# A change to a kernel

A Trainium2 kernel in raw Bass. Each change is traced through the code before it is run; then its result is given, and at the end why.

## The inputs

The reference program's inputs, by name, type and shape:

~~~text
x: float32 [12500, 256]
src: int32 [212500]
dst: int32 [212500]
edge_weight: float32 [212500]
L0_ffn_gamma: float32 [256]
L0_ffn_beta: float32 [256]
L0_ffn_Wr: float32 [256, 8]
L0_ffn_br: float32 [8]
L0_ffn_W1: float32 [8, 256, 512]
L0_ffn_b1: float32 [8, 512]
L0_ffn_W2: float32 [8, 512, 256]
L0_ffn_b2: float32 [8, 256]
~~~

## The kernel

This version passes the check below. Parts that the changes do not touch are left out, as marked.

~~~python
import numpy as np
import concourse.bass as bass
from concourse import mybir
from contextlib import ExitStack
F32 = mybir.dt.float32
F32R = mybir.dt.float32r
BF16 = mybir.dt.bfloat16
I32 = mybir.dt.int32
U32 = mybir.dt.uint32
ALU = mybir.AluOpType
ACT = mybir.ActivationFunctionType
AX = mybir.AxisListType
P = 128
N, D = 12500, 256
NEDGE = 212500
E, H = 8, 512
EPS = 1e-5
KD, KH = D // P, H // P
# ... lines 19 to 23 left out
G = 7
TILES = -(-N // P)
GROUPS = TILES // G
LAST = N - (TILES - 1) * P
CAP = (TILES + 1) * P
NT = 204
SPARE = NT - 2 * N // P
# ... lines 31 to 42 stand in the diff
def used(g, s):
    return G * g + max(s - 1, 0)
# ... lines 45 to 52 stand in the diff
        self.engine, self.sem, self.start, self.n = engine, sem, start, 0
    def did(self, ins):
        ins.then_inc(self.sem, 1)
        self.n += 1
    def wait(self, apart=None):
        self.engine.wait_ge(self.sem, self.start + self.n)
        if apart is not None:
            self.engine.sem_inc(apart, 1)
    def then(self, ins):
        self.did(ins)
        self.wait()
def build(nc, x, src, dst, edge_weight, gamma, beta, Wr, br, W1, b1, W2, b2, out):
    ctx = ExitStack()
    with ctx:
        def sb(name, shape, dt):
            return ctx.enter_context(nc.sbuf_tensor(name, shape, dt))
# ... lines 69 to 76 stand in the diff
        w2l = sb("w2l", [P, E, KH, D], F32R)
        b1p = sb("b1p", [P, H], BF16)
        b2p = sb("b2p", [P, D], BF16)
        pick_e = sb("pick_e", [P, E, P], BF16)
        XG = G * D
        arena_x = sb("arena_x", [P, 3 * XG], F32)
        xg = [arena_x[:, b * XG:(b + 1) * XG].rearrange("p (s d) -> p s d", s=G) for b in range(2)]
        xn = arena_x[:, 2 * XG:3 * XG].rearrange("p (s d) -> p s d", s=G)
# ... lines 85 to 92 left out
        arena_z = sb("arena_z", [P, 2 * G * ROW], F32)
        ECT = EBLK * EROWS
        keyT = arena_z[:, 0:ECT]
        diag_key = arena_z[:, ECT:ECT + PICK * P].rearrange("p (j n) -> p j n", j=PICK)
        zg = [arena_z[:, b * G * ROW:(b + 1) * G * ROW].rearrange("p (s d) -> p s d", s=G) for b in range(2)]
        arena_s = sb("arena_s", [P, 2 * ECT], F32)
        score = arena_s[:, 0:ECT]
        junk = arena_s[:, ECT:2 * ECT]
        edge_no = junk.bitcast(I32)
        raw = [arena_x[0:EROWS, 0:ECOLS], arena_x[0:EROWS, ECOLS:2 * ECOLS]]
        key_raw = raw[0]
# ... lines 104 to 109 stand in the diff
        zin = [arena_s[:, 4 * D + i * ROW:4 * D + (i + 1) * ROW] for i in range(ZB)]
        EO = 4 * D + ZB * ROW
        hact = arena_s[:, EO:EO + H]
        ysb = [arena_s[:, EO + H + i * D:EO + H + (i + 1) * D] for i in range(2)]
        table = sb("table", [P, KD, D], F32)
        ident = sb("ident", [P, P], F32)
        ones = sb("ones", [P, P], F32)
        onesb = sb("onesb", [P, P], BF16)
        before = sb("before", [P, P], BF16)
# ... lines 119 to 126 left out
        wrg = sb("wrg", [P, KD, E], F32)
# ... lines 128 to 146 left out
        bn6 = sb("bn6", [P, 2, G, 6], F32)
        mv = sb("mv", [P, 2, G, 2], F32)
# ... lines 149 to 155 stand in the diff
        oh = sb("oh", [P, 2, G, E], F32)
        best = sb("best", [P, 2, G], F32)
        which = sb("which", [P, 2, G], F32)
# ... lines 159 to 178 left out
        filler = sb("filler", [P, ROW], F32)
# ... lines 180 to 183 left out
        second = [sb(f"second{i}", [P, 1], F32) for i in range(2)]
        ywt = [sb(f"ywt{i}", [P, 1], F32) for i in range(2)]
        yid = [sb(f"yid{i}", [P, 1], U32) for i in range(2)]
        psum = ctx.enter_context(nc.psum_tensor("psum", [P, 8, 512], F32))
        bank = [psum[:, i, :] for i in range(8)]
        s_const = sem("s_const")
        const_step = sem("const_step")
        dve_passed = sem("dve_passed")
        pool_passed = sem("pool_passed")
# ... lines 193 to 218 left out
        bias_in = sem("bias_in")
        lbias_mm = sem("lbias_mm")
        lbias_ready = sem("lbias_ready")
# ... lines 222 to 230 stand in the diff
        g_ready = sem("g_ready")
        g_added = sem("g_added")
        z_ready = sem("z_ready")
        zT_mm = sem("zT_mm")
        zT_ready = sem("zT_ready")
        logits_ready = sem("logits_ready")
# ... lines 237 to 242 left out
        sent = [sem(f"sent{i}") for i in range(2)]
# ... lines 244 to 246 left out
        filled = sem("filled")
# ... lines 248 to 256 left out
        hh_ready = sem("hh_ready")
        hl_ready = sem("hl_ready")
# ... lines 259 to 276 stand in the diff
            for i, a in enumerate((src, dst)):
                sp.dma_start(raw[i].bitcast(a.dtype), a.rearrange("(p c) -> p c", p=EROWS)).then_inc(raw_in, 16)
# ... lines 279 to 286 left out
            def load_w1(e):
                for k in range(KD):
                    wait_from(sp, w_read, 2 * e - 1 + k)
                    wait_from(sp, w_high, 4 * e - 2 + 2 * k)
                    sp.dma_start(stage[k], W1[bass.ds(e, 1), k * P:(k + 1) * P, :].rearrange("a p h -> p (a h)")).then_inc(stage_in[k], 16)
# ... lines 292 to 294 left out
            with sp.Fori(0, E) as e:
                for k in range(2):
# ... lines 297 to 300 left out
                    sp.dma_start(stage[k].rearrange("p (k d) -> p k d", k=2),
                                 W2[bass.ds(e, 1), 2 * k * P:2 * (k + 1) * P, :].rearrange("a (k p) d -> p (a k) d", p=P)).then_inc(stage_in[k], 16)
            def load_x(g, b, full=True):
                if full:
                    sp.dma_start(xg[b][:, :, :], x_tiled[:, bass.ds(g * G, G), :]).then_inc(x_in[b], 16)
# ... lines 306 to 316 stand in the diff
            sp.wait_ge(table_ready, 1)
            load_x(1, 1)
            sp.wait_ge(bias_split, 1)
            sp.wait_ge(b_zeroed, 1)
            for q in range(3):
                sp.dma_start(b1p[q * E:(q + 1) * E, :], bpart[:, q, 0:H]).then_inc(bias_in, 16)
# ... lines 323 to 344 stand in the diff
                r = sp.value_load(tile_i[0:1, 1, bass.ds(4 * i + u, 1)], min_val=0, max_val=SLOTS - P)
                sp.dma_start(zin[u % ZB][:, :], slots[bass.ds(r, P), :]).then_inc(z_in[u % ZB], 16)
            sp.wait_ge(bias_in, 6 * 16)
            for u in range(ZB):
                load_z(0, u)
            with sp.Fori(1, NT // ZB) as i:
                for u in range(ZB):
# ... lines 352 to 375 stand in the diff
            pool.memset(before[:, :], 1.0).then_inc(s_const, 1)
            pool.wait_ge(s_const, 3)
            pool.affine_select(out=ident[:, :], in_=ident[:, :], compare_op=ALU.not_equal, fill=1.0,
                               base=0, pattern=[[-1, P]], channel_multiplier=1)
            pool.affine_select(out=before[:, :], in_=before[:, :], compare_op=ALU.is_gt, fill=0.0,
                               base=0, pattern=[[1, P]], channel_multiplier=-1)
# ... lines 382 to 386 left out
            for q in range(3):
                pool.affine_select(out=pick_e[:, :, :], in_=pick_e[:, :, :], compare_op=ALU.not_equal, fill=1.0,
                                   base=-q * E, pattern=[[-1, E], [0, P]], channel_multiplier=1).then_inc(const_step, 1)
# ... lines 390 to 399 left out
            pool.iota(tok[:, :], pattern=[[P, G]], base=0, channel_multiplier=1, allow_small_or_imprecise_dtypes=True).then_inc(s_const, 1)
# ... lines 401 to 405 left out
            def fetch(r):
                wait_apart(pool, wanted_ready, r + 1, pool_passed)
                for j in range(PICK):
                    pool.indirect_dma_start(pw[:, j:j + 1], None, edge_weight.rearrange("(n a) -> n a", a=1),
                                            bass.IndirectOffsetOnAxis(ap=wanted[:, j:j + 1], axis=0)).then_inc(weights_in, 16)
# ... lines 411 to 425 left out
            def send(g, b, full=True):
                wait_apart(pool, routed, g + 1, pool_passed)
                for s in range(G):
                    n = P if full or s < G - 1 else LAST
                    for k in range(2):
                        pool.indirect_dma_start(slots[:, :], bass.IndirectOffsetOnAxis(ap=pos[b][0:n, k, s:s + 1], axis=0),
                                                zg[b][0:n, s, :], None).then_inc(sent[b], 16)
            with pool.Fori(0, GROUPS // 2 - 1) as i:
                for u in range(2):
# ... lines 435 to 445 stand in the diff
                return bank[b][:, 0:n]
            pe.wait_ge(s_const, 4)
            pe.wait_ge(keys_ready, 1)
            for i in range(EBLK):
                m = P if i < EBLK - 1 else ELAST
                nc.tensor.transpose(bank[i // 4][0:m, (i % 4) * P:(i % 4) * P + EROWS],
                                    key_raw[:, i * P:i * P + m], ident[0:EROWS, 0:EROWS]).then_inc(block_turned, 1)
            pe.wait_ge(block_out, 4)
            pe.wait_ge(n_edge_ready, 1)
            nc.tensor.transpose(bank[5][0:1, 0:P], n_edge[:, :], ident[:, :]).then_inc(n_edge_turned, 1)
            pe.wait_ge(wrg_ready, 1)
            for k in range(KD):
                last = nc.tensor.matmul(bank[6][:, 0:E], betb[:, k, :], wr[:, k, :], start=(k == 0), stop=(k == KD - 1))
            last.then_inc(lbias_mm, 1)
            for e in range(E):
                for k in range(KD):
                    pe.wait_ge(stage_in[k], 16 * e + 16)
                    nc.tensor.matmul(bank[7][0:E, :], bet_e[:, k, e, :], stage[k], start=(e + k == 0),
                                     stop=(e == E - 1 and k == KD - 1)).then_inc(w_read, 1)
            pe.wait_ge(n_max_ready, 1)
            most = pe.value_load(n_max[0:1, 0:1], min_val=0, max_val=ECT)
            def picks(r):
                pe.wait_ge(diag_ready, r + 1)
                for q in range(2):
                    nc.tensor.matmul(bank[q], ones[:, :], diag_key[:, 4 * q:4 * q + 4, :].rearrange("p j n -> p (j n)"), start=True, stop=True)
                    last = nc.tensor.matmul(bank[2 + q], ones[:, :], diag_no[:, 4 * q:4 * q + 4, :].rearrange("p j n -> p (j n)"), start=True, stop=True)
                last.then_inc(rows_ready, 1)
                for j in range(PICK):
                    pe.wait_ge(hot_ready, PICK * r + j + 1)
                    for m in range(KD):
                        last = nc.tensor.matmul(bank[4 * (1 - j % 2) + m], hot_s[j % 2][:, m * P:(m + 1) * P],
                                                hot_d[j % 2].rearrange("p a n -> p (a n)"), start=True, stop=True)
                    last.then_inc(new_ready, 1)
# ... lines 479 to 483 left out
            def turn_x(g, s):
                c = G * g + s
                pe.wait_ge(xn_ready, c + 1)
                for k in range(KD):
                    last = nc.tensor.transpose(bank[s % 2][:, k * P:(k + 1) * P], xn[:, s, k * P:(k + 1) * P], ident[:, :])
                last.then_inc(xT_mm, 1)
            def edge_product(g, s):
                c = G * g + s
                pe.wait_ge(xT_ready, c + 1)
                wait_from(pe, g_added, used(g, s))
                for k in range(KD):
# ... lines 495 to 539 stand in the diff
            pe.wait_ge(tables_ready, 1)
            pe.wait_ge(w_low, 4 * E)
            pe.wait_ge(bias_in, 6 * 16)
            def turn_z(i, u):
                pe.wait_ge(z_in[u % ZB], 16 * (i + u // ZB) + 16)
                wait_from(pe, xl_ready, 4 * i + u - 1)
                for k in range(KD):
                    last = nc.tensor.transpose(bank[u % 2][:, k * P:(k + 1) * P], zin[u % ZB][:, k * P:(k + 1) * P], ident[:, :])
                last.then_inc(zx_mm, 1)
            def up(i, u):
# ... lines 550 to 555 left out
                for k in range(KD):
                    for xs, ws in ((xh, w1h), (xh, w1l), (xl, w1h)):
                        last = nc.tensor.matmul(o, xs[b][:, k * P:(k + 1) * P], ws[:, bass.ds(e, 1), k, :].rearrange("p a h -> p (a h)"),
                                                start=False, stop=(k == KD - 1 and xs is xl))
                last.then_inc(h_mm, 1)
            def turn_h(i, u):
# ... lines 562 to 564 left out
                for k in range(KH):
                    last = nc.tensor.transpose(bank[4 + b][:, k * P:(k + 1) * P], hact[:, k * P:(k + 1) * P], ident[:, :])
                last.then_inc(hT_mm, 1)
            def down(i, u):
# ... lines 569 to 574 left out
                for k in range(KH):
                    for hs, ws in ((hh, w2h), (hh, w2l), (hl, w2h)):
                        last = nc.tensor.matmul(o, hs[:, k * P:(k + 1) * P], ws[:, bass.ds(e, 1), k, :].rearrange("p a h -> p (a h)"),
# ... lines 578 to 601 left out
        def _(dve):
# ... lines 603 to 632 left out
            def pick_round(r, start):
# ... lines 634 to 671 left out
                for j in range(PICK):
# ... lines 673 to 677 left out
                    t.wait(apart=dve_passed)
# ... lines 679 to 688 left out
            v.tensor_tensor(lbias[:, :], bank[6][:, 0:E], brb[:, :], ALU.add).then_inc(lbias_ready, 1)
# ... lines 690 to 692 left out
            for q in range(3):
                t.did(v.tensor_copy(bpart[:, q, 0:H], b1row[:, :]))
                last = v.tensor_copy(bpart[:, q, H:H + D], b2row[:, :])
                if q < 2:
                    t.then(last)
                    t.did(v.tensor_tensor(b1row[:, :], b1row[:, :], bpart[:, q, 0:H], ALU.subtract))
                    t.then(v.tensor_tensor(b2row[:, :], b2row[:, :], bpart[:, q, H:H + D], ALU.subtract))
            last.then_inc(bias_split, 1)
            def over_tiles(a):
# ... lines 702 to 731 stand in the diff
                t.did(v.tensor_tensor(lg[:, :, :], bank[6][:, 0:G * E].rearrange("p (s e) -> p s e", s=G), over_tiles(lbias[:, :]), ALU.add))
                yield
                for k, l in ((0, lg), (1, lg2)):
                    t.wait()
                    t.did(v.tensor_reduce(best[:, k, :], l[:, :, :], AX.X, ALU.max))
                    yield
                    t.wait()
                    t.did(v.tensor_tensor(tmp8[:, :, :], l[:, :, :], over_experts(best[:, k, :]), ALU.is_equal))
                    yield
                    t.wait()
                    t.did(v.tensor_tensor(tmp8[:, :, :], tmp8[:, :, :], over_tiles(first_e[:, :]), ALU.mult))
                    yield
                    t.wait()
                    t.did(v.tensor_reduce(which[:, k, :], tmp8[:, :, :], AX.X, ALU.max))
                    yield
                    t.wait()
                    t.did(v.tensor_tensor(oh[:, k, :, :], over_tiles(first_e[:, :]), over_experts(which[:, k, :]), ALU.is_equal))
                    yield
                    if k == 0:
                        t.wait()
                        t.did(v.scalar_tensor_tensor(out=lg2[:, :, :], in0=oh[:, 0, :, :], scalar=-3.0e38, in1=lg[:, :, :], op0=ALU.mult, op1=ALU.add))
                        yield
                v.tensor_tensor(gap[:, :], best[:, 1, :], best[:, 0, :], ALU.subtract).then_inc(gap_ready, 1)
                t.wait()
# ... lines 756 to 770 left out
                t.wait()
# ... lines 772 to 778 left out
                t.wait()
# ... lines 780 to 782 left out
                t.wait()
                t.did(v.tensor_copy(zg[b][:, :, D + 2], wtop[:, :]))
                t.did(v.tensor_tensor(wsec[:, :], egap[:, :], wtop[:, :], ALU.mult))
                with nc.allow_low_precision(reason="summed in float32, whole numbers below 2^24"):
                    t.did(v.tensor_reduce(pos[b][:, 0, :], tmp8[:, :, :], AX.X, ALU.add))
                yield
                t.wait()
                t.did(v.tensor_tensor(zg[b][:, :, D + 3], wsec[:, :], wtop[:, :], ALU.subtract))
                t.did(v.tensor_tensor(tmp8[:, :, :], oh[:, 1, :, :], rank[:, :, :], ALU.mult))
                yield
                t.wait()
                with nc.allow_low_precision(reason="summed in float32, whole numbers below 2^24"):
# ... lines 795 to 848 stand in the diff
                    group(2 * i + u, u)
            group(GROUPS - 2, 0, loads=2)
            group(GROUPS - 1, 1, last=True)
            for _ in route(GROUPS - 1, 1, full=False):
                pass
            t = Steps(dve, count_step, 0)
            dve.wait_ge(count_mm, 1)
            t.then(v.tensor_copy(cnt[:, :], bank[6][:, 0:E]))
# ... lines 857 to 863 left out
            for e in range(E):
                t.did(v.scalar_tensor_tensor(out=tile_e[:, :], in0=iota_d[:, 0:NT], scalar=ends[:, e:e + 1], in1=tile_e[:, :], op0=ALU.is_ge, op1=ALU.add))
                t.then(v.tensor_scalar(tmp_t[:, :], iota_d[:, 0:NT], ends[:, e:e + 1], jump[:, e:e + 1], ALU.is_ge, ALU.mult))
                t.then(v.tensor_tensor(tile_row[:, :], tile_row[:, :], tmp_t[:, :], ALU.add))
            v.tensor_scalar(tile_i[:, 0, :], tile_e[0:1, :], float(E - 1), None, ALU.min)
            v.tensor_copy(tile_i[:, 1, :], tile_row[0:1, :]).then_inc(tables_ready, 1)
            def meta(i, u):
                j, b = 4 * i + u, u % 2
                z = zin[u % ZB]
                dve.wait_ge(z_in[u % ZB], 16 * (i + u // ZB) + 16)
                wait_from(dve, y_ready[b], 2 * i + u // 2)
# ... lines 875 to 881 stand in the diff
                b = u % 2
                dve.wait_ge(xh_ready, 4 * i + u + 1)
                v.tensor_tensor(xl[b][:, :], bank[b][:, 0:D], xh[b][:, :].bitcast(F32), ALU.subtract).then_inc(xl_ready, 1)
            def h_low(i, u):
                dve.wait_ge(hh_ready, 4 * i + u + 1)
                v.tensor_tensor(hl[:, :], bank[4 + u % 2][:, :], hh[:, :].bitcast(F32), ALU.subtract).then_inc(hl_ready, 1)
# ... lines 888 to 897 left out
            with dve.Fori(1, NT // 4 - 1) as i:
                for u in range(4):
                    tile_step(i, u)
            last_i = NT // 4 - 1
            tile_step(last_i, 0)
# ... lines 903 to 917 stand in the diff
                return nc.scalar.activation(out_, in_, ACT.Copy)
            act.wait_ge(s_const, 4)
            tv = keyT.rearrange("p (b r) -> p b r", b=EBLK)
            for q in range(4):
                hi = min(4 * q + 4, EBLK)
                act.wait_ge(block_turned, hi)
                full = hi - 4 * q - (1 if q == 3 else 0)
# ... lines 925 to 930 left out
            def high1(e):
                for k in range(KD):
                    act.wait_ge(stage_in[k], 16 * e + 16)
                    nc.scalar.activation(w1h[:, bass.ds(e, 1), k, :].rearrange("p a h -> p (a h)"), stage[k], ACT.Copy,
                                         scale=gam[:, k:k + 1]).then_inc(w_high, 1)
                    wait_from(act, w_low, 2 * e - 1 + k)
                    nc.scalar.activation(scaled[k], stage[k], ACT.Copy, scale=gam[:, k:k + 1]).then_inc(w_high, 1)
            high1(0)
            with act.Fori(1, E) as e:
                high1(e)
            with act.Fori(0, E) as e:
                for k in range(2):
                    act.wait_ge(stage_in[k], 16 * e + 16 * E + 16)
                    copy(w2h[:, bass.ds(e, 1), 2 * k:2 * k + 2, :].rearrange("p a k d -> p (a k d)"), stage[k]).then_inc(w_high, 1)
# ... lines 945 to 980 stand in the diff
                act.wait_ge(zx_mm, j + 1)
                wait_from(act, h_mm, j - 1)
                copy(xh[b][:, :], bank[b][:, 0:D]).then_inc(xh_ready, 1)
            def gelu(i, u):
# ... lines 985 to 987 left out
                nc.scalar.activation(hact[:, :], bank[2 + b][:, :], ACT.Gelu).then_inc(h_ready, 1)
            def h_high(i, u):
# ... lines 990 to 992 left out
                copy(hh[:, :], bank[4 + b][:, :]).then_inc(hh_ready, 1)
            def y_scale(i, u):
# ... lines 995 to 997 left out
                wait_from(act, y_out[b], 32 * i + 16 * (u // 2))
                nc.scalar.activation(ysb[b][:, :], bank[6 + b][:, 0:D], ACT.Copy, scale=ywt[b][:, :]).then_inc(y_ready[b], 1)
# ... lines 1000 to 1010 left out
            with act.Fori(1, NT // 4 - 1) as i:
                for u in range(4):
                    tile_step(i, u)
            last_i = NT // 4 - 1
            tile_step(last_i, 0)
            tile_step(last_i, 1)
            gelu(last_i, 3)
# ... lines 1018 to 1032 stand in the diff
    import concourse.bacc as bacc
    from concourse.bass_utils import run_bass_kernel_spmd
    nc = bacc.Bacc("TRN2", target_bir_lowering=False, num_devices=1)
    arrays, args = {}, []
    for name in _INS:
# ... lines 1038 to 1044 stand in the diff
~~~

## The check

Each version is built for the chip and then run in the instruction-level simulator with its race detector on. The run must end, and the outputs must be finite and agree with the reference within bounds. A version can fail by a data race, a semaphore race, a deadlock, NaN or inf, wrong values, a read of memory that it has not written, or a refusal by the build. The simulator fills memory that was never written with NaN and refuses most reads of bytes that still belong to an earlier tile.

## Change 1, to the kernel above

~~~diff
--- before.py
+++ after.py
@@ -31,12 +31,8 @@
 SLOTS = E * CAP + SPARE * P
 META = 4
 ROW = D + META
-NOWHERE = 1.0e6
-FLAT = N * D // P
-CC = 1000
-PIECES = FLAT // CC
+OUT_ROWS = N + P
 ZB = 4
-CB = 3
 def wait_from(engine, sem, value):
     if not isinstance(value, int) or value > 0:
         engine.wait_ge(sem, value)
@@ -45,8 +41,8 @@
 def wait_apart(engine, sem, value, apart):
     engine.wait_ge(sem, value)
     engine.sem_inc(apart, 1)
-STATS_FIRST = 26
-STATS_STEPS = 41
+X_STEPS = 26
+STATS_STEPS = 26
 ROUTE_STEPS = 32
 class Steps:
     def __init__(self, engine, sem, start):
@@ -69,8 +65,6 @@
         def sem(name):
             return ctx.enter_context(nc.semaphore(name))
         slots = nc.dram_tensor("slots", [SLOTS, ROW], F32, kind="Internal").ap()
-        x1_dram = nc.dram_tensor("x1_dram", [N, D], F32, kind="Internal").ap()
-        y_dram = nc.dram_tensor("y_dram", [2 * N, D], F32, kind="Internal").ap()
         w1h = sb("w1h", [P, E, KD, H], F32R)
         w1l = sb("w1l", [P, E, KD, H], F32R)
         w2h = sb("w2h", [P, E, KH, D], F32R)
@@ -104,6 +98,7 @@
         diag_no = junk[:, 0:PICK * P].rearrange("p (j n) -> p j n", j=PICK)
         xT = [arena_s[:, i * D:(i + 1) * D] for i in range(2)]
         zT = [arena_s[:, (2 + i) * D:(3 + i) * D] for i in range(2)]
+        x1g = arena_s[:, 4 * D:4 * D + XG].rearrange("p (s d) -> p s d", s=G)
         bpart = arena_s[0:E, 9 * D:9 * D + 3 * (H + D) // 2].bitcast(BF16).rearrange("e (q n) -> e q n", q=3)
         tile_row = arena_s[:, 0:NT]
         tmp_t = arena_s[:, NT:2 * NT]
@@ -149,7 +144,7 @@
         var_u = sb("var_u", [P, 2, G], F32)
         rs_a = sb("rs_a", [P, 2, G], F32)
         rs = sb("rs", [P, 2, G], F32)
-        shift = sb("shift", [P, G], F32)
+        shift = sb("shift", [P, 2, G], F32)
         lg = sb("lg", [P, G, E], F32)
         lg2 = sb("lg2", [P, G, E], F32)
         tmp8 = sb("tmp8", [P, G, E], F32)
@@ -222,9 +217,11 @@
         wrg_ready = sem("wrg_ready")
         scratch_ready = sem("scratch_ready")
         x_in = [sem(f"x_in{i}") for i in range(2)]
-        x1_out = [sem(f"x1_out{i}") for i in range(2)]
+        x1_out = sem("x1_out")
         stats_step = sem("stats_step")
-        scale_ready = sem("scale_ready")
+        x_step = sem("x_step")
+        x_scale_ready = sem("x_scale_ready")
+        z_scale_ready = sem("z_scale_ready")
         xn_ready = sem("xn_ready")
         xT_mm = sem("xT_mm")
         xT_ready = sem("xT_ready")
@@ -259,18 +256,8 @@
         y_mm = sem("y_mm")
         y_ready = [sem(f"y_ready{i}") for i in range(2)]
         y_out = [sem(f"y_out{i}") for i in range(2)]
-        c_in = [sem(f"c_in{i}") for i in range(CB)]
-        c_step = sem("c_step")
-        c_ready = sem("c_ready")
-        c_out = [sem(f"c_out{i}") for i in range(CB)]
         x_tiled = x[0:(TILES - 1) * P, :].rearrange("(n p) d -> p n d", p=P)
-        x1_tiled = x1_dram[0:(TILES - 1) * P, :].rearrange("(n p) d -> p n d", p=P)
-        c_x = [arena_x[:, i * CC:(i + 1) * CC] for i in range(CB)]
-        c_a = [arena_z[:, i * CC:(i + 1) * CC] for i in range(CB)]
-        c_b = [arena_s[:, i * CC:(i + 1) * CC] for i in range(CB)]
-        x1_flat = x1_dram.rearrange("n d -> (n d)").rearrange("(p c) -> p c", p=P)
-        y_flat = [y_dram[k * N:(k + 1) * N, :].rearrange("n d -> (n d)").rearrange("(p c) -> p c", p=P) for k in range(2)]
-        out_flat = out.rearrange("n d -> (n d)").rearrange("(p c) -> p c", p=P)
+        out_tiled = out[0:(TILES - 1) * P, :].rearrange("(n p) d -> p n d", p=P)
         block = ctx.enter_context(nc.Block())
         @block.sync
         def _(sp):
@@ -306,11 +293,9 @@
                 else:
                     sp.dma_start(xg[b][:, 0:G - 1, :], x_tiled[:, g * G:g * G + G - 1, :]).then_inc(x_in[b], 16)
                     sp.dma_start(xg[b][0:LAST, G - 1, :], x[(TILES - 1) * P:N, :]).then_inc(x_in[b], 16)
-            def turn_over(g, b, i, full=True):
+            def turn_over(g, b, full=True):
                 sp.wait_ge(g_added, G * (g + 1))
-                sp.dma_start(x1_tiled[:, bass.ds(g * G, G), :], xg[b][:, :, :]).then_inc(x1_out[b], 16)
-                sp.wait_ge(x1_out[b], 16 * (i + 1))
-                sp.wait_ge(z_ready, G * (g + 1))
+                sp.dma_start(out_tiled[:, bass.ds(g * G, G), :], x1g[:, :, :]).then_inc(x1_out, 16)
                 load_x(g + 2, b, full)
             sp.wait_ge(w_low, 4 * E)
             load_x(0, 0)
@@ -323,22 +308,23 @@
                 sp.dma_start(b2p[q * E:(q + 1) * E, :], bpart[:, q, H:H + D]).then_inc(bias_in, 16)
             with sp.Fori(0, GROUPS // 2 - 2) as i:
                 for u in range(2):
-                    turn_over(2 * i + u, u, i)
-            turn_over(GROUPS - 4, 0, GROUPS // 2 - 2)
-            turn_over(GROUPS - 3, 1, GROUPS // 2 - 2, full=False)
+                    turn_over(2 * i + u, u)
+            turn_over(GROUPS - 4, 0)
+            turn_over(GROUPS - 3, 1, full=False)
             sp.wait_ge(g_added, G * (GROUPS - 1))
-            sp.dma_start(x1_tiled[:, (GROUPS - 2) * G:(GROUPS - 1) * G, :], xg[0][:, :, :]).then_inc(x1_out[0], 16)
+            sp.dma_start(out_tiled[:, (GROUPS - 2) * G:(GROUPS - 1) * G, :], x1g[:, :, :]).then_inc(x1_out, 16)
             sp.wait_ge(g_added, G * GROUPS)
-            sp.dma_start(x1_tiled[:, (GROUPS - 1) * G:TILES - 1, :], xg[1][:, 0:G - 1, :]).then_inc(x1_out[1], 16)
-            sp.dma_start(x1_dram[(TILES - 1) * P:N, :], xg[1][0:LAST, G - 1, :]).then_inc(x1_out[1], 16)
-            sp.wait_ge(s_const, 1)
+            sp.dma_start(out_tiled[:, (GROUPS - 1) * G:TILES - 1, :], x1g[:, 0:G - 1, :]).then_inc(x1_out, 16)
+            sp.dma_start(out[(TILES - 1) * P:N, :], x1g[0:LAST, G - 1, :]).then_inc(x1_out, 16)
+            sp.wait_ge(s_const, 4)
+            sp.dma_start(out[N:OUT_ROWS, :], filler[:, 0:D]).then_inc(filled, 16)
             sp.dma_start(slots[E * CAP:SLOTS, :].rearrange("(n p) d -> p n d", p=P),
                          filler[:, :].unsqueeze(1).to_broadcast([P, SPARE, ROW])).then_inc(filled, 16)
             sp.wait_ge(tables_ready, 1)
             for e in range(E):
                 r = sp.value_load(tail_i[0:1, e:e + 1], min_val=0, max_val=E * CAP)
                 sp.dma_start(slots[bass.ds(r, P), :], filler[:, :]).then_inc(filled, 16)
-            sp.wait_ge(filled, 16 * (E + 1))
+            sp.wait_ge(filled, 16 * (E + 2))
             for b in range(2):
                 sp.wait_ge(sent[b], 16 * 2 * G * GROUPS // 2)
             def load_z(i, u):
@@ -352,24 +338,11 @@
                     sp.wait_ge(zx_mm, ZB * i + u - 3)
                     sp.wait_ge(meta_ready, ZB * i + u - 3)
                     load_z(i, u)
-            for q in range(2):
-                sp.wait_ge(y_out[q], 16 * NT // 2)
-                sp.wait_ge(x1_out[q], 16 * GROUPS // 2 + 16 * q)
-            def load_piece(k, b, i):
-                wait_from(sp, c_out[b], 16 * i)
-                for buf, flat in ((c_x, x1_flat), (c_a, y_flat[0]), (c_b, y_flat[1])):
-                    sp.dma_start(buf[b], flat[:, bass.ds(k * CC, CC)]).then_inc(c_in[b], 16)
-            for b in range(CB):
-                load_piece(b, b, 0)
-            with sp.Fori(1, PIECES // CB) as i:
-                for b in range(CB):
-                    load_piece(CB * i + b, b, i)
-            load_piece(PIECES - 1, 0, PIECES // CB)
         @block.gpsimd
         def _(pool):
             pool.memset(filler[:, 0:D], 0.0)
-            pool.memset(filler[:, D + 1:ROW], 0.0)
-            pool.memset(filler[:, D:D + 1], NOWHERE).then_inc(s_const, 1)
+            pool.memset(filler[:, D + 1:ROW], 0.0).then_inc(s_const, 1)
+            pool.iota(filler[:, D:D + 1], pattern=[[0, 1]], base=N, channel_multiplier=1, allow_small_or_imprecise_dtypes=True)
             pool.memset(ident[:, :], 0.0).then_inc(s_const, 1)
             pool.memset(onesb[:, :], 1.0)
             pool.memset(pick_e[:, :, :], 0.0)
@@ -435,11 +408,23 @@
                     send(2 * i + u, u)
             send(GROUPS - 2, 0)
             send(GROUPS - 1, 1, full=False)
-            with pool.Fori(0, NT // 2) as i:
+            def scatter_add(i, u):
+                wait_apart(pool, y_ready[u], i + 1, pool_passed)
+                if isinstance(i, int):
+                    wait_from(pool, y_out[1 - u], 16 * (i + u))
+                else:
+                    wait_apart(pool, y_out[1 - u], 16 * (i + u), pool_passed)
+                pool.indirect_dma_start(out[:, :], bass.IndirectOffsetOnAxis(ap=yid[u][:, 0:1], axis=0),
+                                        ysb[u][:, :], None, compute_op=ALU.add).then_inc(y_out[u], 16)
+            pool.wait_ge(x1_out, 16 * (GROUPS + 1))
+            pool.wait_ge(filled, 16 * (E + 2))
+            for u in range(2):
+                scatter_add(0, u)
+            with pool.Fori(1, NT // 2) as i:
                 for u in range(2):
-                    wait_apart(pool, y_ready[u], i + 1, pool_passed)
-                    pool.indirect_dma_start(y_dram[:, :], bass.IndirectOffsetOnAxis(ap=yid[u][:, 0:1], axis=0),
-                                            ysb[u][:, :], None, bounds_check=2 * N - 1, oob_is_err=False).then_inc(y_out[u], 16)
+                    scatter_add(i, u)
+            for u in range(2):
+                pool.wait_ge(y_out[u], 16 * NT // 2)
         @block.tensor
         def _(pe):
             def wide(b, n):
@@ -495,45 +480,54 @@
                     last = nc.tensor.matmul(bank[2 + s % 2][:, 0:D], xT[s % 2][:, k * P:(k + 1) * P], table[:, k, :],
                                             start=(k == 0), stop=(k == KD - 1))
                 last.then_inc(g_ready, 1)
-            def edges(g):
-                for s in range(G):
-                    turn_x(g, s)
-                    if s > 0:
-                        edge_product(g, s - 1)
-                edge_product(g, G - 1)
-            def router(g, b):
-                def logits(s):
-                    pe.wait_ge(zT_ready, G * g + s + 1)
-                    for k in range(KD):
-                        last = nc.tensor.matmul(bank[6][:, s * E:(s + 1) * E], zT[s % 2][:, k * P:(k + 1) * P], wrg[:, k, :],
-                                                start=(k == 0), stop=(k == KD - 1))
-                    last.then_inc(logits_ready, 1)
-                for s in range(G):
-                    pe.wait_ge(z_ready, G * g + s + 1)
-                    for k in range(KD):
-                        last = nc.tensor.transpose(bank[4 + s % 2][:, k * P:(k + 1) * P], zg[b][:, s, k * P:(k + 1) * P], ident[:, :])
-                    last.then_inc(zT_mm, 1)
-                    if s > 0:
-                        logits(s - 1)
-                logits(G - 1)
+            def turn_z(g, s, b):
+                pe.wait_ge(z_ready, G * g + s + 1)
+                for k in range(KD):
+                    last = nc.tensor.transpose(bank[4 + s % 2][:, k * P:(k + 1) * P], zg[b][:, s, k * P:(k + 1) * P], ident[:, :])
+                last.then_inc(zT_mm, 1)
+            def logits(g, s):
+                pe.wait_ge(zT_ready, G * g + s + 1)
+                for k in range(KD):
+                    last = nc.tensor.matmul(bank[6][:, s * E:(s + 1) * E], zT[s % 2][:, k * P:(k + 1) * P], wrg[:, k, :],
+                                            start=(k == 0), stop=(k == KD - 1))
+                last.then_inc(logits_ready, 1)
             def ranks(g):
                 pe.wait_ge(chosen_ready, g + 1)
                 nc.tensor.matmul(bank[7][:, 0:G * E], before[:, :], chosen[:, :, :].rearrange("p s e -> p (s e)"), start=True, stop=False)
                 nc.tensor.matmul(bank[7][:, 0:G * E], onesb[:, :], earlier[:, :, :].rearrange("p s e -> p (s e)"),
                                  start=False, stop=True).then_inc(rank_ready, 1)
-            def group(g, b):
-                edges(g)
-                if not (isinstance(g, int) and g == 0):
-                    ranks(g - 1)
-                router(g, b)
+            def group(g, b, x_side=True, z_side=True, older=True):
+                if x_side:
+                    turn_x(g, 0)
+                    turn_x(g, 1)
+                    edge_product(g, 0)
+                    turn_x(g, 2)
+                    edge_product(g, 1)
+                if z_side:
+                    turn_z(g - 1, 0, 1 - b)
+                    turn_z(g - 1, 1, 1 - b)
+                    logits(g - 1, 0)
+                if older:
+                    ranks(g - 2)
+                for s in range(2, G):
+                    if x_side:
+                        edge_product(g, s)
+                        if s + 1 < G:
+                            turn_x(g, s + 1)
+                    if z_side:
+                        turn_z(g - 1, s, 1 - b)
+                        logits(g - 1, s - 1)
+                if z_side:
+                    logits(g - 1, G - 1)
             pe.wait_ge(table_ready, 1)
             pe.wait_ge(lbias_ready, 1)
             pe.wait_ge(bias_split, 1)
-            for g in range(2):
-                group(g, g)
+            group(0, 0, z_side=False, older=False)
+            group(1, 1, older=False)
             with pe.Fori(1, GROUPS // 2) as i:
                 for u in range(2):
                     group(2 * i + u, u)
+            group(GROUPS, 0, x_side=False)
             ranks(GROUPS - 1)
             pe.wait_ge(routed, GROUPS)
             nc.tensor.matmul(bank[6][:, 0:E], onesb[:, :], total[:, :], start=True, stop=True).then_inc(count_mm, 1)
@@ -702,30 +696,44 @@
                 return a.unsqueeze(1).to_broadcast([P, G, E])
             def over_experts(a):
                 return a.unsqueeze(2).to_broadcast([P, G, E])
-            def rsqrt(t, a, fill):
+            def rsqrt(t, a):
                 u, w, r = var_u[:, a, :], rs_a[:, a, :], rs[:, a, :]
                 t.wait()
                 t.did(v.tensor_scalar(w.bitcast(I32), u.bitcast(I32), 1, None, ALU.arith_shift_right))
-                fill()
+                yield
                 t.wait()
                 t.did(v.tensor_scalar(r.bitcast(I32), w.bitcast(I32), -1.0, float(0x5f3759df), ALU.mult, ALU.add))
+                yield
                 for _ in range(3):
-                    fill()
                     t.wait()
                     t.did(v.tensor_tensor(w, r, r, ALU.mult))
-                    fill()
+                    yield
                     t.wait()
                     t.did(v.scalar_tensor_tensor(out=w, in0=w, scalar=-0.5, in1=u, op0=ALU.mult, op1=ALU.mult))
-                    fill()
+                    yield
                     t.wait()
                     t.did(v.scalar_tensor_tensor(out=r, in0=w, scalar=1.5, in1=r, op0=ALU.add, op1=ALU.mult))
-            def x_scales(t, g):
-                t.wait()
-                v.scalar_tensor_tensor(out=shift[:, :], in0=mv[:, 1, :, 0], scalar=-1.0, in1=rs[:, 1, :], op0=ALU.mult, op1=ALU.mult).then_inc(scale_ready, 1)
-            def x_stats(t, g, b, loads=1):
+                    yield
+            def shifts(a, ready):
+                v.scalar_tensor_tensor(out=shift[:, a, :], in0=mv[:, a, :, 0], scalar=-1.0, in1=rs[:, a, :], op0=ALU.mult, op1=ALU.mult).then_inc(ready, 1)
+            def x_scales(g, b, loads=1):
+                t = Steps(dve, x_step, X_STEPS * g)
                 dve.wait_ge(x_in[b], 8 * (g - b) + 16 * loads)
                 for s in range(G):
                     t.did(v.bn_stats(bn6[:, 1, s, :], xg[b][:, s, :]))
+                    yield
+                t.wait(apart=dve_passed)
+                for s in range(G):
+                    t.did(v.bn_aggr(mv[:, 1, s, :], bn6[:, 1, s, :]))
+                    yield
+                t.wait()
+                t.did(v.tensor_scalar(var_u[:, 1, :], mv[:, 1, :, 1], 1.0, EPS, ALU.mult, ALU.add))
+                yield
+                for _ in rsqrt(t, 1):
+                    yield
+                t.wait()
+                shifts(1, x_scale_ready)
+                assert t.n == X_STEPS, t.n
             def route(g, b, full=True):
                 t = Steps(dve, route_step, ROUTE_STEPS * g)
                 dve.wait_ge(logits_ready, G * g + G)
@@ -795,54 +803,47 @@
                     v.tensor_reduce(pos[b][:, 1, :], tmp8[:, :, :], AX.X, ALU.add).then_inc(routed, 1)
                 assert t.n == ROUTE_STEPS or not full, t.n
             def group(g, b, first=False, last=False, loads=1):
-                t = Steps(dve, stats_step, STATS_STEPS * g + STATS_FIRST)
+                t = Steps(dve, stats_step, STATS_STEPS * g)
+                scales = iter(()) if last else x_scales(g + 1, 1 - b, loads)
                 router = iter(()) if first else route(g - 1, 1 - b)
-                def fill():
-                    next(router, None)
+                def fill(steps):
+                    next(steps, None)
+                if not first:
+                    dve.wait_ge(x1_out, 16 * g)
                 for s in range(G):
-                    fill()
+                    fill(scales)
                     dve.wait_ge(g_ready, G * g + s + 1)
-                    v.tensor_tensor(xg[b][:, s, :], bank[2 + s % 2][:, 0:D], xg[b][:, s, :], ALU.add).then_inc(g_added, 1)
-                    fill()
+                    v.tensor_tensor(x1g[:, s, :], bank[2 + s % 2][:, 0:D], xg[b][:, s, :], ALU.add).then_inc(g_added, 1)
+                    fill(scales)
+                    fill(scales)
                     if s > 0:
                         dve.wait_ge(g_added, G * g + s)
-                        t.did(v.bn_stats(bn6[:, 0, s - 1, :], xg[b][:, s - 1, :]))
-                        fill()
+                        t.did(v.bn_stats(bn6[:, 0, s - 1, :], x1g[:, s - 1, :]))
+                        fill(scales)
+                for _ in scales:
+                    pass
                 dve.wait_ge(g_added, G * g + G)
-                t.did(v.bn_stats(bn6[:, 0, G - 1, :], xg[b][:, G - 1, :]))
-                if not last:
-                    x_stats(t, g + 1, 1 - b, loads)
+                t.did(v.bn_stats(bn6[:, 0, G - 1, :], x1g[:, G - 1, :]))
+                fill(router)
+                fill(router)
                 t.wait(apart=dve_passed)
-                for a in range(1 if last else 2):
-                    for s in range(G):
-                        t.did(v.bn_aggr(mv[:, a, s, :], bn6[:, a, s, :]))
+                for s in range(G):
+                    t.did(v.bn_aggr(mv[:, 0, s, :], bn6[:, 0, s, :]))
+                fill(router)
                 t.wait()
                 t.did(v.tensor_scalar(var_u[:, 0, :], mv[:, 0, :, 1], 1.0 + EPS, EPS * EPS, ALU.mult, ALU.add))
-                if not last:
-                    t.did(v.tensor_scalar(var_u[:, 1, :], mv[:, 1, :, 1], 1.0, EPS, ALU.mult, ALU.add))
-                rsqrt(t, slice(0, 1 if last else 2), fill)
-                if not last:
-                    x_scales(t, g + 1)
-                else:
-                    t.wait()
-                wait_from(dve, sent[b], 16 * G * (g - b))
-                for s in range(G):
-                    v.tensor_scalar(zg[b][:, s, 0:D], xg[b][:, s, :], mv[:, 0, s, 0:1], rs[:, 0, s:s + 1], ALU.subtract, ALU.mult).then_inc(z_ready, 1)
+                fill(router)
+                for _ in rsqrt(t, 0):
+                    fill(router)
+                t.wait()
+                shifts(0, z_scale_ready)
                 for _ in router:
                     pass
-                return t.n
-            t = Steps(dve, stats_step, 0)
-            x_stats(t, 0, 0)
-            t.wait()
-            for s in range(G):
-                t.did(v.bn_aggr(mv[:, 1, s, :], bn6[:, 1, s, :]))
-            t.wait()
-            t.did(v.tensor_scalar(var_u[:, 1, :], mv[:, 1, :, 1], 1.0, EPS, ALU.mult, ALU.add))
-            rsqrt(t, slice(1, 2), lambda: None)
-            x_scales(t, 0)
-            assert t.n == STATS_FIRST, t.n
-            n = group(0, 0, first=True)
-            assert n == STATS_STEPS, n
+                assert t.n == STATS_STEPS, t.n
+            dve.wait_ge(bias_in, 6 * 16)
+            for _ in x_scales(0, 0):
+                pass
+            group(0, 0, first=True)
             group(1, 1)
             with dve.Fori(1, GROUPS // 2 - 1) as i:
                 for u in range(2):
@@ -875,7 +876,7 @@
                 wait_from(dve, y_out[b], 32 * i + 16 * (u // 2))
                 v.tensor_scalar(second[b][:, :], z[:, D + 1:D + 2], tile_e[:, bass.ds(j, 1)], None, ALU.not_equal).then_inc(meta_step, 1)
                 dve.wait_ge(meta_step, j + 1)
-                v.scalar_tensor_tensor(out=yid[b][:, :], in0=second[b][:, :], scalar=float(N), in1=z[:, D:D + 1], op0=ALU.mult, op1=ALU.add)
+                v.tensor_copy(yid[b][:, :], z[:, D:D + 1])
                 v.scalar_tensor_tensor(out=ywt[b][:, :], in0=second[b][:, :], scalar=z[:, D + 3:D + 4], in1=z[:, D + 2:D + 3],
                                        op0=ALU.mult, op1=ALU.add).then_inc(meta_ready, 1)
             def x_low(i, u):
@@ -903,15 +904,6 @@
             tile_step(last_i, 1)
             meta(last_i, 3)
             h_low(last_i, 3)
-            def add_piece(k, b, i, t):
-                dve.wait_ge(c_in[b], 48 * i + 48)
-                t.then(v.tensor_tensor(c_a[b], c_a[b], c_b[b], ALU.add))
-                v.tensor_tensor(c_x[b], c_a[b], c_x[b], ALU.add).then_inc(c_ready, 1)
-            with dve.Fori(0, PIECES // CB) as i:
-                t = Steps(dve, c_step, CB * i)
-                for b in range(CB):
-                    add_piece(CB * i + b, b, i, t)
-            add_piece(PIECES - 1, 0, PIECES // CB, Steps(dve, c_step, PIECES - 1))
         @block.scalar
         def _(act):
             def copy(out_, in_):
@@ -945,36 +937,58 @@
             def x_norm(g, s, b):
                 wait_from(act, xT_mm, G * (g - 1) + s + 1)
                 nc.scalar.activation(xn[:, s, :], xg[b][:, s, :], ACT.Identity, scale=rs[:, 1, s:s + 1],
-                                     bias=shift[:, s:s + 1]).then_inc(xn_ready, 1)
+                                     bias=shift[:, 1, s:s + 1]).then_inc(xn_ready, 1)
+            def z_norm(g, s, b):
+                nc.scalar.activation(zg[b][:, s, 0:D], x1g[:, s, :], ACT.Identity, scale=rs[:, 0, s:s + 1],
+                                     bias=shift[:, 0, s:s + 1]).then_inc(z_ready, 1)
             def x_copy(g, s):
                 act.wait_ge(xT_mm, G * g + s + 1)
                 wait_from(act, g_ready, used(g, s))
                 copy(xT[s % 2], bank[s % 2][:, 0:D]).then_inc(xT_ready, 1)
-            def z_copies(g):
-                for s in range(G):
-                    act.wait_ge(zT_mm, G * g + s + 1)
-                    wait_from(act, logits_ready, used(g, s))
-                    copy(zT[s % 2], bank[4 + s % 2][:, 0:D]).then_inc(zT_ready, 1)
-            def group(g, b):
-                act.wait_ge(scale_ready, g + 1)
-                x_norm(g, 0, b)
-                if not (isinstance(g, int) and g == 0):
-                    z_copies(g - 1)
-                for s in range(1, G):
-                    x_norm(g, s, b)
-                    x_copy(g, s - 1)
-                x_copy(g, G - 1)
-                if not (isinstance(g, int) and g == 0):
-                    exp_gap(g - 1)
+            def z_copy(g, s):
+                act.wait_ge(zT_mm, G * g + s + 1)
+                wait_from(act, logits_ready, used(g, s))
+                copy(zT[s % 2], bank[4 + s % 2][:, 0:D]).then_inc(zT_ready, 1)
+            def group(g, b, x_side=True, z_side=True, older=True):
+                if x_side:
+                    act.wait_ge(x_scale_ready, g + 1)
+                    x_norm(g, 0, b)
+                    x_norm(g, 1, b)
+                    x_copy(g, 0)
+                    x_norm(g, 2, b)
+                    x_copy(g, 1)
+                    for s in range(3, G):
+                        x_norm(g, s, b)
+                if z_side:
+                    act.wait_ge(z_scale_ready, g)
+                    wait_from(act, sent[1 - b], 16 * G * (g - 1 - (1 - b)))
+                    z_norm(g - 1, 0, 1 - b)
+                    z_norm(g - 1, 1, 1 - b)
+                if older:
+                    exp_gap(g - 2)
+                if z_side:
+                    z_copy(g - 1, 0)
+                    z_norm(g - 1, 2, 1 - b)
+                    z_copy(g - 1, 1)
+                    z_norm(g - 1, 3, 1 - b)
+                for s in range(2, G):
+                    if x_side:
+                        x_copy(g, s)
+                    if z_side:
+                        if s + 2 < G:
+                            z_norm(g - 1, s + 2, 1 - b)
+                        z_copy(g - 1, s)
             def exp_gap(g):
                 act.wait_ge(gap_ready, g + 1)
                 nc.scalar.activation(egap[:, :], gap[:, :], ACT.Exp).then_inc(egap_ready, 1)
-            for g in range(2):
-                group(g, g)
-            with act.Fori(1, GROUPS // 2) as i:
+            group(0, 0, z_side=False, older=False)
+            group(1, 1, older=False)
+            group(2, 0)
+            group(3, 1)
+            with act.Fori(2, GROUPS // 2) as i:
                 for u in range(2):
                     group(2 * i + u, u)
-            z_copies(GROUPS - 1)
+            group(GROUPS, 0, x_side=False)
             exp_gap(GROUPS - 1)
             def x_high(i, u):
                 j, b = 4 * i + u, u % 2
@@ -1018,15 +1032,6 @@
             y_scale(last_i, 2)
             h_high(last_i, 3)
             y_scale(last_i, 3)
-            with act.Fori(0, PIECES // CB) as i:
-                for b in range(CB):
-                    k = CB * i + b
-                    act.wait_ge(c_ready, k + 1)
-                    act.dma_start(out_flat[:, bass.ds(k * CC, CC)], c_x[b]).then_inc(c_out[b], 16)
-            act.wait_ge(c_ready, PIECES)
-            act.dma_start(out_flat[:, (PIECES - 1) * CC:PIECES * CC], c_x[0]).then_inc(c_out[0], 16)
-            for b in range(CB):
-                act.wait_ge(c_out[b], 16 * (PIECES // CB) + 16 * (b == 0))
 _INS = ['x', 'src', 'dst', 'edge_weight', 'L0_ffn_gamma', 'L0_ffn_beta', 'L0_ffn_Wr', 'L0_ffn_br', 'L0_ffn_W1', 'L0_ffn_b1',
         'L0_ffn_W2', 'L0_ffn_b2']
 def kernel(**inputs):
@@ -1038,7 +1043,7 @@
         a = np.ascontiguousarray(inputs[name])
         arrays[f"in_{name}_dram"] = a
         args.append(nc.dram_tensor(f"in_{name}_dram", a.shape, mybir.dt.from_np(a.dtype), kind="ExternalInput").ap())
-    args.append(nc.dram_tensor("out_0_dram", (N, D), F32, kind="ExternalOutput").ap())
+    args.append(nc.dram_tensor("out_0_dram", (OUT_ROWS, D), F32, kind="ExternalOutput").ap())
     build(nc, *args)
     r = run_bass_kernel_spmd(nc, [arrays], core_ids=[0])
-    return r.results[0]["out_0_dram"]
+    return r.results[0]["out_0_dram"][0:N]
~~~

### Trace

1. The diff in order.
   - Constants: NOWHERE, CC, CB go; OUT_ROWS = 12628; X_STEPS = 26, STATS_STEPS = 26.
   - `x1_dram` and `y_dram` go.
   - `x1g` is a new view on `arena_s` [1024, 2816); `shift` gains an axis.
   - Semaphores: one `x1_out`; `x_step`, `x_scale_ready`, `z_scale_ready`; the `c_*` ones go.
   - SP: `turn_over` stores `x1g` to `out` and no longer waits on `x1_out` or `z_ready`; pad rows of `out` are filled; the final pass goes.
   - Pool: filler column D becomes an iota; the y scatter accumulates into `out`.
   - PE: z transposes and logits (banks 4 to 6) interleave with edge products (banks 0 to 3).
   - DVE: x and z statistics are separated; the add writes `x1g`; `yid` is a plain copy.
   - ACT: `z_norm` takes over the write of `zg` from DVE; order is interleaved.
   - Host: output is sliced to N rows.

2. Sizes and step counts. TILES = 98, GROUPS = 14, LAST = 84. `x_scales` counts 7 bn_stats + 7 bn_aggr + 1 + (1 + 1 + 9) = 26, equal to X_STEPS. `group` counts the same 26 = STATS_STEPS. Both asserts hold.

3. Does `x1g` collide with `bpart`? `bpart` starts at 9*256 = 2304 and slots 5 and 6 of `x1g` cover [2304, 2816). `dve.wait_ge(bias_in, 6 * 16)` precedes every group, and six DMAs read `bpart`, so all are complete. That wait depends on `bias_split`, issued earlier on DVE. Closed.

4. Filler and `out`. The iota on `filler[:, D:D + 1]` gives 12500 + p, exact in float32. SP waits `s_const` 4, whose last increment is on the `tok` iota, later in the same Pool stream. Each Pool core does its share of the filler iota before its share of `tok`, so the bytes are there. `filled` collects 1 + 1 + 8 = 10 DMAs = 16*(E+2). The stores cover tiles 0 to 96, the 84-row tail and the pad rows; `x1_out` ends at 15 DMAs = 16*(GROUPS+1), which Pool awaits before its first accumulate.

5. Can accumulates lose additions? The Trainium skill's DMA page warns that duplicate indices within one DMA, or two accumulates in flight on the same bytes, lose an addend. Within one tile of one expert a token occurs once, and filler rows have distinct partition numbers. Across DMAs, trip i, u = 0 waits `y_out[1]` >= 16*i and u = 1 waits `y_out[0]` >= 16*(i+1): trip 0 u = 1 needs 16, trip 1 u = 0 needs `y_out[1]` 16, trip 101 u = 1 needs 1632. The chain is serial. The filler's weight columns are zero, so pad rows add 0.

6. `rs[:, 1]` and `shift[:, 1]`: x_scales(g+1) runs inside group g while ACT may still do x_norm(g). The fills number 3 after s = 0, then 7, 11, 15; the 17th, which writes `rs[:, 1]`, falls after the wait for g_ready of s = 4. That product needs `x_copy(g, 4)`, which ACT issues after `x_norm(g, 6)`, and ACT is strict FIFO. Ordered.

7. `rs[:, 0]`, `shift[:, 0]`: z_norm(g-1) reads them in ACT group g; DVE rewrites them in group g after `fill(router)`, whose first trip does `dve.wait_ge(logits_ready, ...)` for all seven tiles of g-1. Those logits need every z_norm(g-1). Ordered.

8. `zg` and `sent`: ACT group 3 has g-1 = 2, buffer 0, and waits 16*7*2 = 224, the 14 sends of group 0. Route's metadata writes follow logits, hence follow that wait. Closed.

9. `x1g` has one buffer. Who reads group g-1's data, and does DVE wait for each reader before `v.tensor_tensor(x1g[:, s, :], ...)` of group g? The readers are the store, bn_stats (same engine) and `z_norm(g - 1, s, 1 - b)` on ACT. The store is covered by `dve.wait_ge(x1_out, 16 * g)`. No line of the DVE group waits on `z_ready`.
   - Transitive route for s = 0, g = 1: DVE waits g_ready 8. PE issues it in `edge_product(1, 0)`, ahead of `turn_z(0, 0, 0)`. It needs xT_ready 8 from `x_copy(1, 0)`.
   - ACT group(1, 1) order: x_norm 0, x_norm 1, x_copy 0, x_norm 2, x_copy 1, x_norm 3 to 6, then `act.wait_ge(z_scale_ready, g)`, then z_norm(0, 0) and z_norm(0, 1). So x_copy(1, 0) precedes the read of `x1g[:, 0, :]`.
   - `x_in` for g+1 comes from `turn_over(g-1)`, which waits only `g_added`; its former `z_ready` wait was removed.
   - `x1_out` 16 shows only that the store of group 0 finished.
   Nothing therefore makes add(1, 0) come after z_norm(0, 0).

10. The other slots. For s = 1, g_ready(g, 1) needs x_copy(g, 1), again before z_norm(g-1, 1): unordered too. For s = 2, x_copy(g, 2) comes after z_norm(g-1, 2) and (g-1, 3) in ACT order: ordered. For s = 6, x_copy(g, 6) comes after z_norm(g-1, 6), issued at s = 4. The gap is exactly slots 0 and 1, in every group from g = 1 on.

11. Tail: zin occupies [1024, 2064) of `arena_s`, under `x1g`. Before `load_z(0, u)` SP waits `tables_ready`, `filled`, `sent` and `bias_in`, none of which shows that group 13's store of `x1g[:, 0:G - 1, :]` is done; only Pool waits 16*15. The DMA page says two DMAs on one queue are not ordered by issue. A second unordered pair, met much later.

12. Deadlock? Route(g-2) gets 15 fills in group g-1 before `z_scale_ready`, while exp_gap(g-2) and ranks(g-2) come after it. Twelve yields are visible up to the gap subtraction; whether the egap and rank waits sit among the next three lies in left-out lines 756 to 782, so this stays open. Banks: turn_x(g, s+1) follows edge_product(g, s), and turn_z(g-1, s) follows logits(g-1, s-2), so no transpose overwrites an uncopied bank. Logits(g-1) in bank 6 follow the lg read, since z_scale_ready is issued after the first router fill.

13. Weighing. Step 9 is a missing order on every schedule: DVE's write to slots 0 and 1 of `x1g` and ACT's read of the previous group, first at g = 1. The store's latency may let z_norm go first in time, so values may come out right, but no semaphore orders the pair and the race detector should report it. The tail race of step 11 is later, and the deadlock of step 12 rests on unseen lines. The forecast is a data race on `x1g`.

Verdict before the run: it fails with a data race (chance of passing: 5 in 100).

### Result

The version failed with a data race.

~~~text
RaceCondition: Single-core race (core 0)
WRITE(arena_s) without proper synchronization with prior op READ(arena_s) which is Activation instruction #77, but this WRITE is only synchronized with Activation instructions through #70.
Prior Instruction I-5014 : ACT Activation wait:S[z_scale_ready]>=1 out=[dt.float32@arena_z_set:[[3640, 128], [1, 256]]] in=[dt.float32@arena_s_set+1024:[[3500, 128], [1, 256]], dt.float32@shift_set:[[14, 128], [1, 1]], dt.float32@rs_set:[[14, 128], [1, 1]], 0] func=ActivationFunctionType.Identity  update:S[z_ready]++1
Current Instruction I-3525 : DVE TensorTensor wait:S[g_ready]>=8 out=[dt.float32@arena_s_set+1024:[[3500, 128], [1, 256]]] in=[dt.float32@psum_set+1024:[[4096, 128], [1, 256]], dt.float32@arena_x_set+1792:[[5376, 128], [1, 256]]] op=AluOpType.add  update:S[g_added]++1
~~~

## Trying a fix

Step 9 found it: `wait:S[g_ready]>=8` on DVE I-3525 is add(1, 0), synchronized through Activation #70, `x_copy(1, 0)`; Activation #77, I-5014, is `z_norm(0, 0)`. DVE needs a `z_ready` wait covering slots 0 and 1. Step 11's tail needs an `x1_out` wait on SP.

~~~diff
--- before.py
+++ after.py
@@ -332,4 +332,5 @@
                 sp.dma_start(zin[u % ZB][:, :], slots[bass.ds(r, P), :]).then_inc(z_in[u % ZB], 16)
             sp.wait_ge(bias_in, 6 * 16)
+            sp.wait_ge(x1_out, 16 * (GROUPS + 1))
             for u in range(ZB):
                 load_z(0, u)
@@ -811,4 +812,5 @@
                 if not first:
                     dve.wait_ge(x1_out, 16 * g)
+                    dve.wait_ge(z_ready, G * (g - 1) + 2)
                 for s in range(G):
                     fill(scales)
~~~

`z_norm(g - 1, 0)` and `z_norm(g - 1, 1)` need only DVE results of groups up to g - 1, so the new wait closes no cycle; slots 2 to 6 stay ordered by `x_copy`. Later `z_ready` increments follow the counted ones on ACT. SP's count of 240 is all 15 stores, issued earlier. The remaining risk is step 12: the 15 router fills before `z_scale_ready` may reach a hidden rank or egap wait and deadlock. Chance of passing: 77 in 100.

The patched version passed the check.

The run confirms that the pair is ordered and that the router fills cause no deadlock; the patched version was not run on a chip. The patch cures the fault and over-orders. Slot 0 also waits for z_norm of slot 1. "Step 11's tail needs an `x1_out` wait on SP" is false: the later filler DMAs and the `filled` wait already order the stores' reads. No run tested either hunk alone.

## Why change 1 failed

The Trainium skill's overview page says that engines are independent and only semaphores order them. Before the change DVE wrote x1 in place in two `xg` buffers and made `zg` itself, and SP waited for `z_ready` before reloading. A chip is exposed too: if ACT lags after `x_copy(1, 0)`, group 0's z could be built from group 1's x1. The wait for the store only makes that less likely.

The trace in hindsight. The forecast was right; step 9 decided it, and step 10 rightly limits it to slots 0 and 1.

Step 10 is very likely false in "in every group from g = 1 on". From g = 2, DVE drains route(g - 2) at the end of group g - 1. That route reads `egap`, so it very likely waits for `exp_gap(g - 2)` (the wait itself would be in left-out lines), and ACT issues `exp_gap(g - 2)` after z_norm(g - 1, 0) and (g - 1, 1). DVE's group 0 has no router, so only g = 1 is then open.

Step 11 is false in "A second unordered pair". Within one queue of one engine, a later packet's write comes after an earlier packet's read. SP's 128-partition filler DMAs follow those stores on the same queue and use all 16 engines, and `sp.wait_ge(filled, 16 * (E + 2))` precedes `load_z`. Step 13 repeats the error in "The tail race of step 11 is later".

Step 12 is false in "turn_x(g, s+1) follows edge_product(g, s)": turn_x 1 and 2 precede edge products 0 and 1. The fact needed, turn_x(g, s) after edge_product(g, s-2), holds. Its deadlock doubt rested on left-out lines; the patched version, with the same fills, ran to its end.

To carry over. When a change moves a read of a single-buffered tile to another engine, check that the next overwrite is ordered after that read, by the read's own semaphore or by a chain of waits. A chain that passes through another instruction of the reading engine covers only what that engine issued before that instruction.
